# A change to a kernel

A Trainium2 kernel in raw Bass. Each change is traced through the code before it is run; then its result is given, and at the end why.

## The inputs

From the reference program:

~~~python
kernel_name = 'mk_lm_tower_d1_tok_ids512_r4_a87ce0'
~~~

The reference program's inputs, by name, type and shape:

~~~text
x: int32 [16, 128]
L0_tok_emb_2: float32 [25000, 128]
L0_tok_emb_3: float32 [25000, 128]
L0_tok_emb_4: float32 [25000, 128]
L0_tok_proj_w: float32 [128, 384]
L0_tok_proj_b: float32 [128]
L0_attn_Wq: float32 [128, 128]
L0_attn_bq: float32 [128]
L0_attn_Wk: float32 [128, 128]
L0_attn_bk: float32 [128]
L0_attn_Wv: float32 [128, 128]
L0_attn_bv: float32 [128]
L0_attn_Wo: float32 [128, 128]
L0_attn_bo: float32 [128]
L0_ffn_gate_weight: float32 [1, 128, 8]
L0_ffn_experts: float32 [8, 128, 128]
~~~

## The kernel

This version passes the check below. Parts that the changes do not touch are left out, as marked.

~~~python
from contextlib import ExitStack
import concourse.bass as bass
from concourse import mybir
F32 = mybir.dt.float32
BF16 = mybir.dt.bfloat16
F16 = mybir.dt.float16
I32 = mybir.dt.int32
U32 = mybir.dt.uint32
ALU = mybir.AluOpType
ACT = mybir.ActivationFunctionType
AX = mybir.AxisListType
P = 128
T, S, D = 16, 128, 128
H = 8
HD = D // H
NG = 3
VOCAB = 25000
E = 8
CAP = S // E
SUPER = 4
TPS = 4
SPT = P // T
SPS = SPT * TPS
SINKHORN_ITERS = 8
LN_EPS = 1e-5
GATE_EPS = 1e-6
ROUND = float(3 * 2 ** 22)
NO_ROW = float(2 ** 20)
UP = 64.0
WINDOW = 4
W_PROJ = 0
W_V = W_PROJ + NG * D
W_O = W_V + D
W_Q = W_O + D
W_K = W_Q + D
W_GATE = W_K + D
W_BIAS = W_GATE + E
W_ALL = W_BIAS + 4
C_IDENT = 0
C_GROUP = C_IDENT + P
C_COS = C_GROUP + 8
C_SIN = C_COS + T
C_ALL_OF_ROW = C_SIN + T
C_ROW_OF = C_ALL_OF_ROW + P
C_LATER = C_ROW_OF + T
C_SLOT = C_LATER + P
C_ALL = C_SLOT + CAP
class Chain:
    def __init__(self, eng, sem, per=0):
        self.eng, self.sem, self.per, self.n = eng, sem, per, 0
    def begin(self):
        self.n = 0
    def step(self, ins, k=0):
        self.n += 1
        ins.then_inc(self.sem, 1)
        self.eng.wait_ge(self.sem, k * self.per + self.n)
def wait_freed(eng, sem, count):
    if not (isinstance(count, int) and count == 0):
        eng.wait_ge(sem, count)
def lm_layer(nc, x_win, emb_2, emb_3, emb_4, weights, experts, bias_rows, consts, rope, pick, edge, out):
    with ExitStack() as ctx:
        def sb(name, shape, dt=F32):
            return ctx.enter_context(nc.sbuf_tensor(name, shape, dt))
        def sem(name):
            return ctx.enter_context(nc.semaphore(name))
        def halves(name, shape):
            return [sb(name + "_hi", shape, F16), sb(name + "_lo", shape, F16)]
# ... lines 68 to 95 left out
        QT = sb("QT", [P, 2, SPS, T], F16)
        KT = halves("KT", [P, SPS, T])
        V1 = halves("V1", [P, TPS, H, HD + 1])
        Qx = sb("Qx", [P, 2, SPS, H, T], F16)
        smax = sb("smax", [P, SPS])
        prob = sb("prob", [P, SPS, T])
        PT = sb("PT", [P, 2, TPS * H, T], F16)
# ... lines 103 to 107 left out
        x2 = sb("x2", [P, TPS, D])
        x2T = halves("x2T", [P, T, S])
# ... lines 110 to 115 left out
        KA = sb("KA", [P, P])
        KAT = sb("KAT", [P, P])
        R = sb("R", [P, T])
# ... lines 119 to 124 left out
        G = sb("G", [P, P])
# ... lines 126 to 141 left out
        bank = [ctx.enter_context(nc.psum_tensor(f"bank{n}", [P, 512], F32)) for n in range(8)]
        PV, HX, QB, KB, VB, SB, PB = (0, 1), 2, 3, 4, 5, 6, 7
        EMBT = (*PV, QB, KB)
        h2_dram = nc.dram_tensor("h2_scratch", (S * T, D), F32, kind="Internal").ap()
        x2_dram = nc.dram_tensor("x2_scratch", (S * T, D), F32, kind="Internal").ap()
        ident = c_sb[:, C_IDENT:C_IDENT + P]
        group = c_sb[:, C_GROUP:C_GROUP + 8]
# ... lines 149 to 168 left out
        q_hi, k_hi, v_hi, q_lo, k_lo, v_lo = (sem(n) for n in ("q_hi", "k_hi", "v_hi", "q_lo", "k_lo", "v_lo"))
        qx_v, qx_a = sem("qx_v"), sem("qx_a")
        scores_done, shifted, probs_ready = sem("scores_done"), sem("shifted"), sem("probs_ready")
        PT_done, PT_hi, PT_lo, px_v, px_a = (sem(n) for n in ("PT_done", "PT_hi", "PT_lo", "px_v", "px_a"))
        pv_done, attn_ready, attnT_done, attnT_hi, attnT_lo = (
            sem(n) for n in ("pv_done", "attn_ready", "attnT_done", "attnT_hi", "attnT_lo"))
        wo_done, h2_ready, x2_ready, x2_ready_a, x2T_done, x2T_hi, x2T_lo = (
            sem(n) for n in ("wo_done", "h2_ready", "x2_ready", "x2_ready_a", "x2T_done", "x2T_hi", "x2T_lo"))
# ... lines 177 to 183 left out
            sem(n) for n in ("scaled_ready", "rowsumB_done", "top_step", "m_ready", "later_done"))
        slot_ready, wg_ready, slotT_done, onehot_ready = (
            sem(n) for n in ("slot_ready", "wg_ready", "slotT_done", "onehot_ready"))
        xg_done, xg_hi, xg_lo, ohT_done, ohT_copied = (
            sem(n) for n in ("xg_done", "xg_hi", "xg_lo", "ohT_done", "ohT_copied"))
        yT_done, yT_copied, y_done, y_hi, y_lo, scat_done, res_ready = (
            sem(n) for n in ("yT_done", "yT_copied", "y_done", "y_hi", "y_lo", "scat_done", "res_ready"))
        gate_ready, split_done, out_stored = sem("gate_ready"), sem("split_done"), sem("out_stored")
        MASKS_V = 6
        LN_TILES_V = 2
        LN_H, LN_H2, LN_BOTH = slice(0, TPS), slice(TPS, 2 * TPS), slice(0, 2 * TPS)
        CHUNK = 4
        NCH = T // CHUNK
        Y_BANK = (4, 2)
        block = ctx.enter_context(nc.Block())
        @block.sync
        def _(sp):
            sp.dma_start(xi[:, :, :], x_win).then_inc(x_in, 16)
            sp.dma_start(edge_sb[:, :, :], edge).then_inc(x_in, 16)
# ... lines 203 to 209 left out
            with sp.Fori(0, SUPER) as k:
                rows = bass.ds(k * (TPS * P), TPS * P)
                sp.wait_ge(h2_ready, k + 1)
                sp.dma_start(h2_dram[rows, :].rearrange("(i p) d -> p i d", p=P), h2[:, :, :]).then_inc(h2_stored, 16)
                sp.wait_ge(x2_ready, k + 1)
                sp.wait_ge(x2_ready_a, k + 1)
                sp.dma_start(x2_dram[rows, :].rearrange("(i p) d -> p i d", p=P), x2[:, :, :]).then_inc(x2_stored, 16)
            sp.wait_ge(x2_stored, 16 * SUPER)
            sp.dma_start(x2s[:, :, :], x2_dram.rearrange("(s t) d -> s t d", t=T)).then_inc(x2s_in, 16)
            sp.wait_ge(h2_stored, 16 * SUPER)
            sp.dma_start(h2s[:, :, :], h2_dram.rearrange("(s t) d -> s t d", t=T)).then_inc(h2s_in, 16)
            for c in range(NCH):
# ... lines 222 to 226 left out
        def _(pool):
            tables = (emb_2, emb_3, emb_4)
            def gather(k):
# ... lines 230 to 232 left out
                for i, n in order:
# ... lines 234 to 241 left out
                    pool.indirect_dma_start(
                        emb[:, i, n, :], None, tables[n],
                        bass.IndirectOffsetOnAxis(ap=idx_all[:, tile, n:n + 1], axis=0),
                        bounds_check=VOCAB - 1, oob_is_err=False).then_inc(gathered[i], 16)
            def add_bo(k):
                pool.wait_ge(h_ready, k + 1)
                pool.tensor_tensor(hb[:, k * TPS:(k + 1) * TPS, :], h[:, :, :],
                                   brow[:, 2:3, :].to_broadcast([P, TPS, D]), ALU.add).then_inc(hb_done, 1)
# ... lines 250 to 263 left out
        def _(act):
            def guess_rstd(n, cols):
                act.wait_ge(var_ready, n + 1)
                act.activation(log_var[:, cols], var_eps[:, cols], ACT.Ln).then_inc(ln_log, 1)
                act.wait_ge(ln_log, n + 1)
                act.activation(rstd0[:, cols], log_var[:, cols], ACT.Exp, scale=-0.5).then_inc(rstd0_ready, 1)
            def apply(n, cols, src, dst, ready):
                act.wait_ge(shift_ready, n + 1)
                for i in range(LN_TILES_V, TPS):
                    at = cols.start + i
                    ins = act.activation(dst[:, i, :], src[:, i, :], ACT.Identity, bias=shift_by[:, at:at + 1],
                                         scale=rstd[:, at:at + 1])
                ins.then_inc(ready, 1)
            def apply_h2(n, k):
                wait_freed(act, x2_stored, k * 16)
                apply(n, LN_H2, h2, x2, x2_ready_a)
            def embed(k, tiles):
                for i in tiles:
                    act.wait_ge(embT_done, k * TPS + i + 1)
                    if not (isinstance(k, int) and k == 0):
                        act.wait_ge(proj_done, (k - 1) * TPS + i + 1)
                    act.activation(embT[0][:, i, :], bank[EMBT[i]][:, 0:NG * D], ACT.Copy).then_inc(embT_hi, 1)
            def copy_h(k):
                act.wait_ge(proj_done, TPS * (k + 1))
                wait_freed(act, hb_done, k)
                act.activation(h[:, :, :], bank[HX][:, :].rearrange("p (i d) -> p i d", d=D), ACT.Copy,
                               scale=1 / UP).then_inc(h_ready, 1)
            def copy_xnT(k):
                act.wait_ge(xnT_done, k + 1)
                wait_freed(act, v_done, k)
                act.activation(xnT[0][:, :, :], bank[HX][:, :].rearrange("p (s t) -> p s t", t=T),
                               ACT.Copy).then_inc(xnT_hi, 1)
            def take_q(k):
                act.wait_ge(q_done, k + 1)
                wait_freed(act, qx_v, k)
                act.activation(QT[:, 0, :, :].rearrange("p s t -> p t s"), bank[QB][:, :].rearrange("p (t s) -> p t s", t=T),
                               ACT.Copy).then_inc(q_hi, 1)
            def take_k(k):
                act.wait_ge(k_done, k + 1)
                wait_freed(act, scores_done, k)
                act.activation(KT[0][:, :, :].rearrange("p s t -> p t s"), bank[KB][:, :].rearrange("p (t s) -> p t s", t=T),
                               ACT.Copy).then_inc(k_hi, 1)
            def mask_q(k):
                act.wait_ge(q_lo, k + 1)
                for g in range(MASKS_V, H):
                    ins = act.activation(Qx[:, :, :, g, :], QT[:, :, :, :], ACT.Copy, scale=group[:, g:g + 1])
                ins.then_inc(qx_a, 1)
            def take_v(k):
                act.wait_ge(v_done, k + 1)
                wait_freed(act, pv_done, k)
                act.activation(V1[0][:, :, :, 0:HD], bank[VB][:, :].rearrange("p (i g d) -> p i g d", i=TPS, d=HD),
                               ACT.Copy).then_inc(v_hi, 1)
            def exps(k):
                act.wait_ge(shifted, k + 1)
                act.activation(prob[:, :, :], prob[:, :, :], ACT.Exp, scale=1 / UP ** 2).then_inc(probs_ready, 1)
            def take_p(k):
                act.wait_ge(PT_done, k + 1)
                wait_freed(act, px_v, k)
                act.activation(PT[:, 0, :, :], bank[PB][:, :].rearrange("p (a t) -> p a t", t=T), ACT.Copy).then_inc(PT_hi, 1)
            def mask_p(k):
                act.wait_ge(PT_lo, k + 1)
                for g in range(MASKS_V, SPT):
                    ins = act.activation(Px[:, :, :, g, :], PT[:, :, :, :], ACT.Copy, scale=group[:, g:g + 1])
                ins.then_inc(px_a, 1)
            def copy_attnT(k):
                act.wait_ge(attnT_done, k + 1)
                act.activation(attnT[0][:, :, :], bank[SB][:, :].rearrange("p (i d) -> p i d", d=D),
                               ACT.Copy).then_inc(attnT_hi, 1)
            def copy_x2T(k):
                act.wait_ge(x2T_done, k + 1)
                dst = x2T[0][:, :, k * SPS:(k + 1) * SPS] if isinstance(k, int) else x2T[0][:, :, bass.ds(k * SPS, SPS)]
                act.activation(dst.rearrange("p t s -> p s t"), bank[VB][:, :].rearrange("p (s t) -> p s t", t=T),
                               ACT.Copy).then_inc(x2T_hi, 1)
            act.preload_act_table_set("natural_log_exp_and_others")
            act.wait_ge(w_in, 16)
            act.activation(w_h[0][:, :], w_sb[:, 0:W_BIAS], ACT.Copy, scale=UP).then_inc(w_hi, 1)
            act.wait_ge(brow_in, 16)
            act.activation(brow_h[0][:, :, :], brow[:, :, :], ACT.Copy, scale=UP).then_inc(w_hi, 1)
            def take_rope(n, j):
                act.wait_ge(rope_mm, 4 * n + j + 1)
                act.activation((wq_rot, wk_rot)[n][0][:, :, 32 * j:32 * j + 32],
                               bank[4 + j][:, :].rearrange("p (t c) -> p t c", c=32), ACT.Copy,
                               scale=HD ** -0.5 if n == 0 else 1.0).then_inc(rope_hi, 1)
            for j in range(4):
                take_rope(0, j)
            act.wait_ge(brotT_done, 1)
            act.activation(b_rotT[0][0:2 * T, :], bank[VB][0:2 * T, 0:D], ACT.Copy).then_inc(brotT_hi, 1)
            embed(0, range(TPS))
            copy_h(0)
            take_rope(1, 0)
            guess_rstd(0, LN_H)
            take_rope(1, 1)
            apply(0, LN_H, h, xn, xn_ready_a)
            take_rope(1, 2)
            take_rope(1, 3)
            copy_xnT(0)
            take_q(0)
            take_k(0)
            mask_q(0)
            take_v(0)
            embed(1, range(TPS))
            copy_h(1)
            guess_rstd(1, LN_H)
            exps(0)
            apply(1, LN_H, h, xn, xn_ready_a)
            def supertile(k, before, a_next, emb_next):
                if a_next:
                    copy_xnT(k + 1)
                take_p(k)
                if before:
                    copy_x2T(k - 1)
                mask_p(k)
                if a_next:
                    take_q(k + 1)
                    take_k(k + 1)
                    mask_q(k + 1)
                    take_v(k + 1)
                copy_attnT(k)
                if emb_next:
                    embed(k + 2, range(TPS))
                    copy_h(k + 2)
                guess_rstd(k + 2, LN_BOTH if emb_next else LN_H2)
                if emb_next:
                    apply(k + 2, LN_H, h, xn, xn_ready_a)
                if a_next:
                    exps(k + 1)
                apply_h2(k + 2, k)
            supertile(0, False, True, True)
            with act.Fori(1, SUPER - 2) as k:
                supertile(k, True, True, True)
            act.wait_ge(exp_in, 16)
            act.activation(exp_h[0][:, :, :], exp_sb[:, :, :], ACT.Copy, scale=UP).then_inc(exp_hi, 1)
            supertile(SUPER - 2, True, True, False)
            supertile(SUPER - 1, True, False, False)
            copy_x2T(SUPER - 1)
            act.wait_ge(x2s_in, 16)
            act.activation(x2s_h[0][:, :, :], x2s[:, :, :], ACT.Copy).then_inc(x2s_hi, 1)
            for step in range(NCH + 2):
                if step < NCH:
                    c = step
                    act.wait_ge(xg_done, c + 1)
                    if c >= 2:
                        act.wait_ge(yT_done, c - 1)
                    act.activation(xg[0][:, c % 2, :, :, :].rearrange("p e b j -> p b e j"),
                                   bank[0][:, :].rearrange("p (b e j) -> p b e j", b=CHUNK, e=E), ACT.Copy).then_inc(xg_hi, 1)
                    act.wait_ge(ohT_done, c + 1)
                    act.activation(onehotT[:, c * CHUNK:(c + 1) * CHUNK, :],
                                   bank[6 + c % 2][:, 0:256].bitcast(F16).rearrange("p (b s) -> p b s", b=CHUNK),
                                   ACT.Copy).then_inc(ohT_copied, 1)
                if 1 <= step <= NCH:
                    c = step - 1
                    act.wait_ge(yT_done, c + 1)
                    act.activation(yT[:, c % 2, :, :, :].rearrange("p b e j -> p e b j"),
                                   bank[3][:, :].rearrange("p (e b j) -> p e b j", b=CHUNK, e=E), ACT.Copy).then_inc(yT_copied, 1)
                if 2 <= step:
                    c = step - 2
# ... lines 420 to 422 left out
                    act.activation(y[0][:, c % 2, :, :], bank[Y_BANK[c % 2]][:, :].rearrange("p (b d) -> p b d", b=CHUNK),
                                   ACT.Copy).then_inc(y_hi, 1)
        @block.tensor
        def _(pe):
            def product(dst, w, x, start=True, stop=True):
                pe.matmul(dst, w[0], x[0], start=start, stop=False)
                pe.matmul(dst, w[0], x[1], start=False, stop=False)
                return pe.matmul(dst, w[1], x[0], start=False, stop=stop)
            def bias(dst, n):
                for part in range(2):
                    pe.matmul(dst, mean_of[:, :], brow_h[part][:, n:n + 1, :].to_broadcast([P, TPS, D]),
                              start=(part == 0), stop=False)
            def rope(n, j):
                if n == 1:
                    pe.wait_ge(rope_lo, j + 1)
                rows, w0 = slice(32 * j, 32 * j + 32), (W_Q, W_K)[n]
                product(bank[4 + j][:, :], [w_h[part][rows, w0:w0 + D] for part in range(2)],
                        [rope_h[rows, part, :, :] for part in range(2)]).then_inc(rope_mm, 1)
            def turn(k, i):
                pe.wait_ge(gathered[i], (k + 1) * (16 * NG))
                if i < 2:
                    if not isinstance(k, int) or k > 1:
                        pe.wait_ge(attn_ready, k - 1)
                else:
                    wait_freed(pe, (q_lo, k_lo)[i - 2], k)
                for n in range(NG):
                    ins = pe.transpose(bank[EMBT[i]][:, n * D:(n + 1) * D], emb[:, i, n, :], ident)
                ins.then_inc(embT_done, 1)
            def project(k, i):
                if i == 0:
                    wait_freed(pe, xnT_lo, k)
                    bias(bank[HX][:, :], 0)
                pe.wait_ge(embT_hi, k * TPS + i + 1)
                pe.wait_ge(embT_lo, k * TPS + i + 1)
                for n in range(NG):
                    ins = product(bank[HX][:, i * D:(i + 1) * D],
                                  [embT[part][:, i, n * D:(n + 1) * D] for part in range(2)],
                                  [w_h[part][:, W_PROJ + n * D:W_PROJ + (n + 1) * D] for part in range(2)],
                                  start=False, stop=(i == TPS - 1 and n == NG - 1))
                ins.then_inc(proj_done, 1)
            def transpose_xn(k):
                pe.wait_ge(xn_ready, k + 1)
                pe.wait_ge(xn_ready_a, k + 1)
                for i in range(TPS):
                    ins = pe.transpose(bank[HX][:, i * D:(i + 1) * D], xn[:, i, :], ident)
                ins.then_inc(xnT_done, 1)
            def rotated(n, b, w, done):
                for part in range(2):
                    pe.matmul(bank[b][:, :], b_rotT[part][:, :], pick_sb[:, n, :], start=(part == 0), stop=False)
                for t in range(T):
                    ins = product(bank[b][:, t * SPS:(t + 1) * SPS], [w[part][:, t, :] for part in range(2)],
                                  [xnT[part][:, :, t] for part in range(2)], start=False, stop=(t == T - 1))
                ins.then_inc(done, 1)
            def query_key(k):
                pe.wait_ge(xnT_hi, k + 1)
                pe.wait_ge(xnT_lo, k + 1)
                rotated(0, QB, wq_rot, q_done)
                rotated(1, KB, wk_rot, k_done)
            def value(k):
                wait_freed(pe, v_lo, k)
                if not isinstance(k, int) or k > 1:
                    pe.wait_ge(x2T_hi, k - 1)
                    pe.wait_ge(x2T_lo, k - 1)
                bias(bank[VB][:, :], 1)
                for i in range(TPS):
                    ins = product(bank[VB][:, i * D:(i + 1) * D],
                                  [xnT[part][:, i * SPT:(i + 1) * SPT, :].rearrange("p s t -> p (s t)") for part in range(2)],
                                  [w_h[part][:, W_V:W_V + D] for part in range(2)], start=False, stop=(i == TPS - 1))
                ins.then_inc(v_done, 1)
            def scores(k):
                pe.wait_ge(k_lo, k + 1)
                pe.wait_ge(qx_v, k + 1)
                pe.wait_ge(qx_a, k + 1)
                wait_freed(pe, attnT_lo, k)
                for s in range(SPS):
                    ins = product(bank[SB][:, s * T:(s + 1) * T],
                                  [Qx[:, part, s, :, :].rearrange("p g t -> p (g t)") for part in range(2)],
                                  [KT[part][:, s, :] for part in range(2)])
                ins.then_inc(scores_done, 1)
            def transpose_x2(k):
                pe.wait_ge(x2_ready, k + 1)
                pe.wait_ge(x2_ready_a, k + 1)
                if isinstance(k, int) and k == SUPER - 1:
                    pe.wait_ge(x2T_hi, k)
                    pe.wait_ge(x2T_lo, k)
                else:
                    pe.wait_ge(v_lo, k + 2)
                for i in range(TPS):
                    ins = pe.transpose(bank[VB][:, i * D:(i + 1) * D], x2[:, i, :], ident)
                ins.then_inc(x2T_done, 1)
            def transpose_prob(k):
                pe.wait_ge(probs_ready, k + 1)
                wait_freed(pe, h2_ready, k)
                for i in range(TPS):
                    ins = pe.transpose(bank[PB][:, i * P:(i + 1) * P],
                                       prob[:, i * SPT:(i + 1) * SPT, :].rearrange("p s t -> p (s t)"), ident)
                ins.then_inc(PT_done, 1)
            def weigh_v(k):
                pe.wait_ge(px_v, k + 1)
                pe.wait_ge(px_a, k + 1)
                pe.wait_ge(v_lo, k + 1)
                for i in range(TPS):
                    for g in range(H):
                        at = ((i % 2) * H + g) * (HD + 1)
                        ins = product(bank[PV[i // 2]][:, at:at + HD + 1],
                                      [Px[:, part, i * H + g, :, :].rearrange("p s t -> p (s t)") for part in range(2)],
                                      [V1[part][:, i, g, :] for part in range(2)])
                ins.then_inc(pv_done, 1)
            def transpose_attn(k):
                pe.wait_ge(attn_ready, k + 1)
                for i in range(TPS):
                    ins = pe.transpose(bank[SB][:, i * D:(i + 1) * D], attn[:, i, :], ident)
                ins.then_inc(attnT_done, 1)
            def project_out(k):
                pe.wait_ge(attnT_hi, k + 1)
                pe.wait_ge(attnT_lo, k + 1)
                for i in range(TPS):
                    ins = product(bank[PB][:, i * D:(i + 1) * D], [attnT[part][:, i, :] for part in range(2)],
                                  [w_h[part][:, W_O:W_O + D] for part in range(2)])
                ins.then_inc(wo_done, 1)
            pe.wait_ge(w_lo, 1)
            pe.wait_ge(rope_in, 16)
            for j in range(4):
                rope(0, j)
            pe.wait_ge(c_in, 16)
            pe.wait_ge(setup_done, 1)
            pe.wait_ge(rope_lo, 2)
            pe.transpose(bank[VB][0:2 * T, 0:D], b_rot[:, :, :].rearrange("p n t -> p (n t)"), ident).then_inc(brotT_done, 1)
            pe.wait_ge(w_lo, 2)
            for i in range(TPS):
# ... lines 553 to 558 left out
                rope(1, j)
            transpose_xn(0)
            pe.wait_ge(rope_lo, 8)
            pe.wait_ge(pick_in, 16)
            query_key(0)
            value(0)
            for i in range(TPS):
                turn(1, i)
            scores(0)
            for i in range(TPS):
                project(1, i)
            def supertile(k, before, a_next, emb_next):
                if a_next:
                    transpose_xn(k + 1)
                transpose_prob(k)
                if before:
                    transpose_x2(k - 1)
                if a_next:
                    query_key(k + 1)
                weigh_v(k)
                if a_next:
                    value(k + 1)
                transpose_attn(k)
                if emb_next:
                    for i in range(TPS):
                        turn(k + 2, i)
                project_out(k)
                if emb_next:
                    for i in range(TPS):
                        project(k + 2, i)
                if a_next:
                    scores(k + 1)
            supertile(0, False, True, True)
            with pe.Fori(1, SUPER - 2) as k:
                supertile(k, True, True, True)
            supertile(SUPER - 2, True, True, False)
            supertile(SUPER - 1, True, False, False)
            transpose_x2(SUPER - 1)
            pe.wait_ge(x2T_hi, SUPER)
            pe.wait_ge(x2T_lo, SUPER)
            for b in range(T):
                ins = product(bank[0][:, b * E:(b + 1) * E], [x2T[part][:, b, :] for part in range(2)],
                              [w_h[part][:, W_GATE:W_GATE + E] for part in range(2)])
            ins.then_inc(logits_done, 1)
            pe.wait_ge(ka_ready, 1)
            pe.transpose(bank[1][:, 0:P], KA[:, :], ident).then_inc(kaT_done, 1)
            with pe.Fori(0, SINKHORN_ITERS - 1) as n:
                pe.wait_ge(r_ready, n + 1)
                pe.matmul(bank[2][:, 0:T], KA[:, :], R[:, :], start=True, stop=True).then_inc(colsum_done, 1)
                pe.wait_ge(c_ready, n + 1)
                pe.matmul(bank[3][:, 0:T], KAT[:, :], Cj[:, :], start=True, stop=True).then_inc(rowsum_done, 1)
            pe.wait_ge(r_ready, SINKHORN_ITERS)
            pe.matmul(bank[2][:, 0:T], KA[:, :], R[:, :], start=True, stop=True).then_inc(colsum_done, 1)
            pe.wait_ge(scaled_ready, 1)
            pe.matmul(bank[3][:, 0:P], scaled[:, :], KAT[:, :], start=True, stop=True).then_inc(rowsumB_done, 1)
            pe.wait_ge(split_done, 1)
            pe.wait_ge(m_ready, 1)
            pe.matmul(bank[4][:, 0:P], later_bf[:, :], M_bf[:, :], start=True, stop=True).then_inc(later_done, 1)
            pe.wait_ge(slot_ready, 1)
            pe.transpose(bank[5][:, 0:P], slot[:, :], ident).then_inc(slotT_done, 1)
            pe.wait_ge(wg_ready, 1)
            pe.transpose(bank[6][:, 0:P], wgate[:, :], ident).then_inc(slotT_done, 1)
            pe.wait_ge(split_done, 1)
            pe.wait_ge(x2s_hi, 1)
# ... lines 623 to 644 left out
            def apply_experts(c):
                pe.wait_ge(xg_hi, c + 1)
                pe.wait_ge(xg_lo, c + 1)
                if c >= 1:
                    pe.wait_ge(yT_copied, c)
                w = CHUNK * CAP
                for e in range(E):
                    ins = product(bank[3][:, e * w:(e + 1) * w], [exp_h[part][:, e, :] for part in range(2)],
                                  [xg[part][:, c % 2, e, :, :] for part in range(2)])
                ins.then_inc(yT_done, 1)
            def turn_y(c):
                pe.wait_ge(yT_copied, c + 1)
                if c >= 2:
                    pe.wait_ge(y_lo, c - 1)
                for b in range(CHUNK):
                    ins = pe.transpose(bank[Y_BANK[c % 2]][:, b * P:(b + 1) * P],
                                       yT[:, c % 2, b, :, :].rearrange("p e j -> p (e j)"), ident)
                ins.then_inc(y_done, 1)
            def scatter(c):
                pe.wait_ge(y_hi, c + 1)
                pe.wait_ge(y_lo, c + 1)
                pe.wait_ge(ohT_copied, c + 1)
                if c >= 1:
                    pe.wait_ge(res_ready, c)
                for b in range(CHUNK):
                    for part in range(2):
                        ins = pe.matmul(bank[5][:, b * D:(b + 1) * D], onehotT[:, c * CHUNK + b, :],
                                        y[part][:, c % 2, b, :], start=(part == 0), stop=(part == 1))
                ins.then_inc(scat_done, 1)
# ... lines 674 to 683 left out
        def _(dve):
            ids = Chain(dve, ids_step)
            def mod_vocab(v):
                ids.step(dve.tensor_scalar(quot[:, :], v, 1.0 / VOCAB, 0.5 / VOCAB - 0.5, ALU.mult, ALU.add))
                ids.step(dve.tensor_scalar(quot[:, :], quot[:, :], ROUND, -ROUND, ALU.add, ALU.add))
                ids.step(dve.scalar_tensor_tensor(v, quot[:, :], -float(VOCAB), v, ALU.mult, ALU.add))
            def emit(n):
                dve.tensor_tensor(idx_all[:, :, n], gram[:, n, :], edge_sb[:, n, :], ALU.add).then_inc(idx_ready, 1)
            def shift_in(dst, prev, byte):
                ids.step(dve.scalar_tensor_tensor(dst, prev, 64.0, byte, ALU.mult, ALU.add))
            dve.wait_ge(x_in, 32)
# ... lines 695 to 726 left out
            ins.then_inc(setup_done, 1)
            def ln_stats(src, cols):
                for i in range(TPS):
                    ins = dve.bn_stats(stats[:, cols.start + i, :], src[:, i, :])
                return ins
            def ln_variance(n, cols):
                even, odd = stats[:, cols, 1], stats[:, cols, 4]
                dve.wait_ge(ln_step, n * LN_STEPS + 1)
                dve.tensor_tensor(mean[:, cols], even, odd, ALU.add)
                dve.tensor_tensor(mdiff[:, cols], even, odd, ALU.subtract)
                dve.tensor_tensor(var_eps[:, cols], stats[:, cols, 2], stats[:, cols, 5], ALU.add).then_inc(ln_step, 1)
                dve.wait_ge(ln_step, n * LN_STEPS + 2)
                dve.tensor_scalar(mean[:, cols], mean[:, cols], 0.5, None, ALU.mult)
                dve.tensor_scalar(var_eps[:, cols], var_eps[:, cols], 1.0 / D, LN_EPS, ALU.mult, ALU.add)
                dve.scalar_tensor_tensor(mdiff[:, cols], mdiff[:, cols], 0.25, mdiff[:, cols], ALU.mult, ALU.mult)\
                    .then_inc(ln_step, 1)
                dve.wait_ge(ln_step, n * LN_STEPS + 3)
                dve.tensor_tensor(var_eps[:, cols], var_eps[:, cols], mdiff[:, cols], ALU.add).then_inc(var_ready, 1)
            def ln_refine(n, cols):
                dve.wait_ge(rstd0_ready, n + 1)
                dve.scalar_tensor_tensor(nwt[:, cols], rstd0[:, cols], -0.5, rstd0[:, cols], ALU.mult, ALU.mult)\
                    .then_inc(ln_step, 1)
                dve.wait_ge(ln_step, n * LN_STEPS + 4)
                dve.tensor_tensor(nwt[:, cols], nwt[:, cols], var_eps[:, cols], ALU.mult).then_inc(ln_step, 1)
                dve.wait_ge(ln_step, n * LN_STEPS + 5)
                dve.scalar_tensor_tensor(rstd[:, cols], nwt[:, cols], 1.5, rstd0[:, cols], ALU.add, ALU.mult)\
                    .then_inc(ln_step, 1)
                dve.wait_ge(ln_step, n * LN_STEPS + 6)
                dve.scalar_tensor_tensor(shift_by[:, cols], mean[:, cols], -1.0, rstd[:, cols], ALU.mult, ALU.mult)\
                    .then_inc(shift_ready, 1)
            def ln_apply(cols, src, dst, ready):
                for i in range(LN_TILES_V):
                    at = cols.start + i
                    ins = dve.tensor_scalar(dst[:, i, :], src[:, i, :], mean[:, at:at + 1], rstd[:, at:at + 1],
                                            ALU.subtract, ALU.mult)
                ins.then_inc(ready, 1)
            LN_STEPS = 6
            def low(dst, src, hi, hi_ready, count, ready):
                dve.wait_ge(hi_ready, count)
                dve.tensor_tensor(dst, src, hi, ALU.subtract).then_inc(ready, 1)
            def embed(k, tiles):
                for i in tiles:
                    low(embT[1][:, i, :], bank[EMBT[i]][:, 0:NG * D], embT[0][:, i, :], embT_hi,
                        k * TPS + i + 1, embT_lo)
            def stats_h(k):
                dve.wait_ge(h_ready, k + 1)
                ln_stats(h, LN_H).then_inc(ln_step, 1)
            def take_xnT(k):
                low(xnT[1][:, :, :], bank[HX][:, :].rearrange("p (s t) -> p s t", t=T), xnT[0][:, :, :], xnT_hi, k + 1, xnT_lo)
            def take_q(k):
                wait_freed(dve, qx_a, k)
                low(QT[:, 1, :, :].rearrange("p s t -> p t s"), bank[QB][:, :].rearrange("p (t s) -> p t s", t=T),
                    QT[:, 0, :, :].rearrange("p s t -> p t s"), q_hi, k + 1, q_lo)
            def mask_q(k, heads):
                dve.wait_ge(q_lo, k + 1)
                wait_freed(dve, scores_done, k)
                for g in heads:
                    ins = dve.tensor_scalar(Qx[:, :, :, g, :], QT[:, :, :, :], group[:, g:g + 1], None, ALU.mult)
                if MASKS_V - 1 in heads:
                    ins.then_inc(qx_v, 1)
            def take_k(k):
                low(KT[1][:, :, :].rearrange("p s t -> p t s"), bank[KB][:, :].rearrange("p (t s) -> p t s", t=T),
                    KT[0][:, :, :].rearrange("p s t -> p t s"), k_hi, k + 1, k_lo)
            def take_v(k):
                low(V1[1][:, :, :, 0:HD], bank[VB][:, :].rearrange("p (i g d) -> p i g d", i=TPS, d=HD),
                    V1[0][:, :, :, 0:HD], v_hi, k + 1, v_lo)
            def maximum(k):
                dve.wait_ge(scores_done, k + 1)
                dve.tensor_reduce(smax[:, :], bank[SB][:, :].rearrange("p (s t) -> p s t", t=T), AX.X, ALU.max)\
                    .then_inc(max_done, 1)
            def subtract_max(k):
                dve.wait_ge(max_done, k + 1)
                dve.tensor_tensor(prob[:, :, :], bank[SB][:, :].rearrange("p (s t) -> p s t", t=T),
                                  smax[:, :].unsqueeze(2).to_broadcast([P, SPS, T]), ALU.subtract).then_inc(shifted, 1)
            def take_p(k):
                wait_freed(dve, px_a, k)
                low(PT[:, 1, :, :], bank[PB][:, :].rearrange("p (a t) -> p a t", t=T), PT[:, 0, :, :], PT_hi, k + 1, PT_lo)
            def mask_p(k, positions):
                dve.wait_ge(PT_lo, k + 1)
                for g in positions:
                    ins = dve.tensor_scalar(Px[:, :, :, g, :], PT[:, :, :, :], group[:, g:g + 1], None, ALU.mult)
                if MASKS_V - 1 in positions:
                    ins.then_inc(px_v, 1)
            def normalise(k):
                dve.wait_ge(pv_done, k + 1)
                o = [bank[PV[n]][:, 0:2 * H * (HD + 1)].rearrange("p (a d) -> p a d", d=HD + 1) for n in range(2)]
                for n in range(2):
                    ins = dve.reciprocal(rden[:, n, :], o[n][:, :, HD])
                ins.then_inc(rden_done, 1)
                dve.wait_ge(rden_done, k + 1)
                for n in range(2):
                    ins = dve.tensor_tensor(attn[:, 2 * n:2 * n + 2, :].rearrange("p i (g d) -> p (i g) d", d=HD),
                                            o[n][:, :, 0:HD], rden[:, n, :].unsqueeze(2).to_broadcast([P, 2 * H, HD]),
                                            ALU.mult)
                ins.then_inc(attn_ready, 1)
            def take_attnT(k):
                low(attnT[1][:, :, :], bank[SB][:, :].rearrange("p (i d) -> p i d", d=D), attnT[0][:, :, :],
                    attnT_hi, k + 1, attnT_lo)
            def residual(k, emb_next):
                dve.wait_ge(wo_done, k + 1)
                dve.wait_ge(hb_done, k + 1)
                wait_freed(dve, h2_stored, k * 16)
                wait_freed(dve, x2_stored, k * 16)
                src = hb[:, k * TPS:(k + 1) * TPS, :] if isinstance(k, int) else hb[:, bass.ds(k * TPS, TPS), :]
                dve.scalar_tensor_tensor(h2[:, :, :], bank[PB][:, :].rearrange("p (i d) -> p i d", d=D), 1 / UP ** 2, src,
                                         ALU.mult, ALU.add).then_inc(h2_ready, 1)
                dve.wait_ge(h2_ready, k + 1)
                ins = ln_stats(h2, LN_H2)
                if not emb_next:
                    ins.then_inc(ln_step, 1)
            def take_rope(n, j):
                dve.wait_ge(rope_hi, 4 * n + j + 1)
                w = (wq_rot, wk_rot)[n]
                dve.scalar_tensor_tensor(w[1][:, :, 32 * j:32 * j + 32],
                                         bank[4 + j][:, :].rearrange("p (t c) -> p t c", c=32),
                                         HD ** -0.5 if n == 0 else 1.0,
                                         w[0][:, :, 32 * j:32 * j + 32], ALU.mult, ALU.subtract).then_inc(rope_lo, 1)
# ... lines 844 to 849 left out
            stats_h(0)
            ln_variance(0, LN_H)
            take_rope(1, 0)
            ln_refine(0, LN_H)
            ln_apply(LN_H, h, xn, xn_ready)
            for j in range(1, 4):
                take_rope(1, j)
            take_xnT(0)
            take_q(0)
            mask_q(0, range(MASKS_V))
            take_k(0)
            take_v(0)
            embed(1, range(TPS))
            maximum(0)
            subtract_max(0)
            stats_h(1)
            ln_variance(1, LN_H)
            ln_refine(1, LN_H)
            ln_apply(LN_H, h, xn, xn_ready)
            def take_x2T(k):
                cols = slice(k * SPS, (k + 1) * SPS) if isinstance(k, int) else bass.ds(k * SPS, SPS)
                low(x2T[1][:, :, cols].rearrange("p t s -> p s t"), bank[VB][:, :].rearrange("p (s t) -> p s t", t=T),
                    x2T[0][:, :, cols].rearrange("p t s -> p s t"), x2T_hi, k + 1, x2T_lo)
            def supertile(k, before, a_next, emb_next):
                if a_next:
                    take_xnT(k + 1)
                take_p(k)
                mask_p(k, range(MASKS_V))
                if before:
                    take_x2T(k - 1)
                if a_next:
                    take_q(k + 1)
                    mask_q(k + 1, range(MASKS_V))
                normalise(k)
                if a_next:
                    take_k(k + 1)
                take_attnT(k)
                if a_next:
                    take_v(k + 1)
                if emb_next:
                    embed(k + 2, range(TPS))
                residual(k, emb_next)
                if emb_next:
                    stats_h(k + 2)
                cols = LN_BOTH if emb_next else LN_H2
                ln_variance(k + 2, cols)
                if a_next:
                    maximum(k + 1)
                ln_refine(k + 2, cols)
                if emb_next:
                    ln_apply(LN_H, h, xn, xn_ready)
                if a_next:
                    subtract_max(k + 1)
                ln_apply(LN_H2, h2, x2, x2_ready)
            supertile(0, False, True, True)
            with dve.Fori(1, SUPER - 2) as k:
                supertile(k, True, True, True)
            dve.wait_ge(exp_hi, 1)
            dve.scalar_tensor_tensor(exp_h[1][:, :, :].rearrange("p e d -> p (e d)"), exp_sb[:, :, :].rearrange("p e d -> p (e d)"),
                                     UP, exp_h[0][:, :, :].rearrange("p e d -> p (e d)"), ALU.mult,
                                     ALU.subtract).then_inc(exp_lo, 1)
            dve.tensor_copy(later_bf[:, :], c_sb[:, C_LATER:C_LATER + P])
            dve.tensor_copy(ident_h[:, :], ident).then_inc(split_done, 1)
            supertile(SUPER - 2, True, True, False)
            supertile(SUPER - 1, True, False, False)
            take_x2T(SUPER - 1)
            sink = Chain(dve, sink_step, per=1)
            dve.wait_ge(logits_done, 1)
            dve.tensor_scalar(KA[:, :], bank[0][:, 0:P], 1 / UP, GATE_EPS, ALU.mult, ALU.max).then_inc(ka_ready, 1)
            dve.wait_ge(ka_ready, 1)
            dve.memset(R[:, :], 1.0).then_inc(r_ready, 1)
            dve.wait_ge(kaT_done, 1)
            dve.tensor_copy(KAT[:, :], bank[1][:, 0:P]).then_inc(kb_ready, 1)
            with dve.Fori(0, SINKHORN_ITERS - 1) as n:
# ... lines 924 to 951 left out
            def one_hot(c):
                n = CHUNK * E
                dve.tensor_tensor(onehot[:, c * CHUNK:(c + 1) * CHUNK, :, :].rearrange("p b e j -> p (b e) j"),
                                  slotT[:, c * n:(c + 1) * n].unsqueeze(2).to_broadcast([P, n, CAP]),
                                  slot_no.unsqueeze(1).to_broadcast([P, n, CAP]), ALU.is_equal).then_inc(onehot_ready, 1)
# ... lines 957 to 1026 left out
def kernel(x, L0_tok_emb_2, L0_tok_emb_3, L0_tok_emb_4, L0_tok_proj_w, L0_tok_proj_b, L0_attn_Wq, L0_attn_bq,
# ... lines 1028 to 1031 left out
    def swap_halves(b):
        return np.asarray(b).reshape(H, 2, HD // 2)[:, ::-1].reshape(D)
# ... lines 1034 to 1051 left out
    args = [nc.dram_tensor(n, a.shape, mybir.dt.from_np(a.dtype), kind="ExternalInput").ap() for n, a in arrays.items()]
    args.append(nc.dram_tensor("out", (T, S, D), F32, kind="ExternalOutput").ap())
# ... lines 1054 to 1056 left out
~~~

## The check

Each version is built for the chip and then run in the instruction-level simulator with its race detector on. The run must end, and the outputs must be finite and agree with the reference within bounds. A version can fail by a data race, a semaphore race, a deadlock, NaN or inf, wrong values, a read of memory that it has not written, or a refusal by the build. The simulator fills memory that was never written with NaN and refuses most reads of bytes that still belong to an earlier tile. The race detector takes semaphore waits and drains, with what follows from them, as order. Queue order serves between TensorE's matmuls and transposes, except in the row-tile case below; on another engine it does not order a compute instruction's write after an earlier compute instruction's read, whatever the distance. It also counts as data races, when nothing orders them, two engines on one PSUM bank and 32-partition quadrant, reads included; two matmuls from different row tiles of one tiling mode into one bank and quadrant; and two Pool instructions in which different Q7 cores both read or both write the same 16 partitions, the cores being counted from each operand's start partition. A wait on an engine's compute instruction covers its earlier compute instructions. Most reads of SBUF or PSUM bytes last written under another tensor's name are refused, padding included.

## Change 1, to the kernel above

~~~diff
--- before.py
+++ after.py
@@ -190,6 +190,7 @@
             sem(n) for n in ("yT_done", "yT_copied", "y_done", "y_hi", "y_lo", "scat_done", "res_ready"))
         gate_ready, split_done, out_stored = sem("gate_ready"), sem("split_done"), sem("out_stored")
         MASKS_V = 6
+        MASKS_QV = 5
         LN_TILES_V = 2
         LN_H, LN_H2, LN_BOTH = slice(0, TPS), slice(TPS, 2 * TPS), slice(0, 2 * TPS)
         CHUNK = 4
@@ -303,11 +304,10 @@
                 wait_freed(act, scores_done, k)
                 act.activation(KT[0][:, :, :].rearrange("p s t -> p t s"), bank[KB][:, :].rearrange("p (t s) -> p t s", t=T),
                                ACT.Copy).then_inc(k_hi, 1)
-            def mask_q(k):
+            def mask_q(k, heads):
                 act.wait_ge(q_lo, k + 1)
-                for g in range(MASKS_V, H):
-                    ins = act.activation(Qx[:, :, :, g, :], QT[:, :, :, :], ACT.Copy, scale=group[:, g:g + 1])
-                ins.then_inc(qx_a, 1)
+                for g in heads:
+                    act.activation(Qx[:, :, :, g, :], QT[:, :, :, :], ACT.Copy, scale=group[:, g:g + 1]).then_inc(qx_a, 1)
             def take_v(k):
                 act.wait_ge(v_done, k + 1)
                 wait_freed(act, pv_done, k)
@@ -332,7 +332,7 @@
             def copy_x2T(k):
                 act.wait_ge(x2T_done, k + 1)
                 dst = x2T[0][:, :, k * SPS:(k + 1) * SPS] if isinstance(k, int) else x2T[0][:, :, bass.ds(k * SPS, SPS)]
-                act.activation(dst.rearrange("p t s -> p s t"), bank[VB][:, :].rearrange("p (s t) -> p s t", t=T),
+                act.activation(dst.rearrange("p t s -> p s t"), bank[PB][:, :].rearrange("p (s t) -> p s t", t=T),
                                ACT.Copy).then_inc(x2T_hi, 1)
             act.preload_act_table_set("natural_log_exp_and_others")
             act.wait_ge(w_in, 16)
@@ -359,26 +359,27 @@
             copy_xnT(0)
             take_q(0)
             take_k(0)
-            mask_q(0)
+            mask_q(0, range(MASKS_QV, H))
             take_v(0)
             embed(1, range(TPS))
+            exps(0)
+            take_p(0)
             copy_h(1)
             guess_rstd(1, LN_H)
-            exps(0)
+            mask_p(0)
             apply(1, LN_H, h, xn, xn_ready_a)
-            def supertile(k, before, a_next, emb_next):
-                if a_next:
-                    copy_xnT(k + 1)
-                take_p(k)
-                if before:
-                    copy_x2T(k - 1)
-                mask_p(k)
+            copy_xnT(1)
+            def rest(k, before, a_next, emb_next):
                 if a_next:
                     take_q(k + 1)
                     take_k(k + 1)
-                    mask_q(k + 1)
+                    mask_q(k + 1, range(MASKS_QV, H - 1))
                     take_v(k + 1)
+                if before:
+                    copy_x2T(k - 1)
                 copy_attnT(k)
+                if a_next:
+                    mask_q(k + 1, range(H - 1, H))
                 if emb_next:
                     embed(k + 2, range(TPS))
                     copy_h(k + 2)
@@ -387,14 +388,20 @@
                     apply(k + 2, LN_H, h, xn, xn_ready_a)
                 if a_next:
                     exps(k + 1)
+                if emb_next:
+                    copy_xnT(k + 2)
                 apply_h2(k + 2, k)
-            supertile(0, False, True, True)
+            def supertile(k, a_next, emb_next):
+                take_p(k)
+                mask_p(k)
+                rest(k, True, a_next, emb_next)
+            rest(0, False, True, True)
             with act.Fori(1, SUPER - 2) as k:
-                supertile(k, True, True, True)
+                supertile(k, True, True)
             act.wait_ge(exp_in, 16)
             act.activation(exp_h[0][:, :, :], exp_sb[:, :, :], ACT.Copy, scale=UP).then_inc(exp_hi, 1)
-            supertile(SUPER - 2, True, True, False)
-            supertile(SUPER - 1, True, False, False)
+            supertile(SUPER - 2, True, False)
+            supertile(SUPER - 1, False, False)
             copy_x2T(SUPER - 1)
             act.wait_ge(x2s_in, 16)
             act.activation(x2s_h[0][:, :, :], x2s[:, :, :], ACT.Copy).then_inc(x2s_hi, 1)
@@ -480,9 +487,6 @@
                 rotated(1, KB, wk_rot, k_done)
             def value(k):
                 wait_freed(pe, v_lo, k)
-                if not isinstance(k, int) or k > 1:
-                    pe.wait_ge(x2T_hi, k - 1)
-                    pe.wait_ge(x2T_lo, k - 1)
                 bias(bank[VB][:, :], 1)
                 for i in range(TPS):
                     ins = product(bank[VB][:, i * D:(i + 1) * D],
@@ -492,7 +496,7 @@
             def scores(k):
                 pe.wait_ge(k_lo, k + 1)
                 pe.wait_ge(qx_v, k + 1)
-                pe.wait_ge(qx_a, k + 1)
+                pe.wait_ge(qx_a, (k + 1) * (H - MASKS_QV))
                 wait_freed(pe, attnT_lo, k)
                 for s in range(SPS):
                     ins = product(bank[SB][:, s * T:(s + 1) * T],
@@ -503,12 +507,11 @@
                 pe.wait_ge(x2_ready, k + 1)
                 pe.wait_ge(x2_ready_a, k + 1)
                 if isinstance(k, int) and k == SUPER - 1:
-                    pe.wait_ge(x2T_hi, k)
-                    pe.wait_ge(x2T_lo, k)
+                    pe.wait_ge(h2_ready, k + 1)
                 else:
-                    pe.wait_ge(v_lo, k + 2)
+                    pe.wait_ge(PT_lo, k + 2)
                 for i in range(TPS):
-                    ins = pe.transpose(bank[VB][:, i * D:(i + 1) * D], x2[:, i, :], ident)
+                    ins = pe.transpose(bank[PB][:, i * D:(i + 1) * D], x2[:, i, :], ident)
                 ins.then_inc(x2T_done, 1)
             def transpose_prob(k):
                 pe.wait_ge(probs_ready, k + 1)
@@ -536,6 +539,7 @@
             def project_out(k):
                 pe.wait_ge(attnT_hi, k + 1)
                 pe.wait_ge(attnT_lo, k + 1)
+                wait_freed(pe, x2T_lo, k)
                 for i in range(TPS):
                     ins = product(bank[PB][:, i * D:(i + 1) * D], [attnT[part][:, i, :] for part in range(2)],
                                   [w_h[part][:, W_O:W_O + D] for part in range(2)])
@@ -565,17 +569,17 @@
             for i in range(TPS):
                 turn(1, i)
             scores(0)
-            for i in range(TPS):
-                project(1, i)
-            def supertile(k, before, a_next, emb_next):
-                if a_next:
-                    transpose_xn(k + 1)
+            project(1, 0)
+            project(1, 1)
+            transpose_prob(0)
+            project(1, 2)
+            project(1, 3)
+            def supertile(k, a_next, emb_next):
                 transpose_prob(k)
-                if before:
-                    transpose_x2(k - 1)
                 if a_next:
                     query_key(k + 1)
                 weigh_v(k)
+                transpose_x2(k - 1)
                 if a_next:
                     value(k + 1)
                 transpose_attn(k)
@@ -588,11 +592,24 @@
                         project(k + 2, i)
                 if a_next:
                     scores(k + 1)
-            supertile(0, False, True, True)
+                if emb_next:
+                    transpose_xn(k + 2)
+            weigh_v(0)
+            transpose_xn(1)
+            query_key(1)
+            value(1)
+            transpose_attn(0)
+            for i in range(TPS):
+                turn(2, i)
+            project_out(0)
+            for i in range(TPS):
+                project(2, i)
+            scores(1)
+            transpose_xn(2)
             with pe.Fori(1, SUPER - 2) as k:
-                supertile(k, True, True, True)
-            supertile(SUPER - 2, True, True, False)
-            supertile(SUPER - 1, True, False, False)
+                supertile(k, True, True)
+            supertile(SUPER - 2, True, False)
+            supertile(SUPER - 1, False, False)
             transpose_x2(SUPER - 1)
             pe.wait_ge(x2T_hi, SUPER)
             pe.wait_ge(x2T_lo, SUPER)
@@ -774,7 +791,7 @@
             def take_xnT(k):
                 low(xnT[1][:, :, :], bank[HX][:, :].rearrange("p (s t) -> p s t", t=T), xnT[0][:, :, :], xnT_hi, k + 1, xnT_lo)
             def take_q(k):
-                wait_freed(dve, qx_a, k)
+                wait_freed(dve, qx_a, k * (H - MASKS_QV))
                 low(QT[:, 1, :, :].rearrange("p s t -> p t s"), bank[QB][:, :].rearrange("p (t s) -> p t s", t=T),
                     QT[:, 0, :, :].rearrange("p s t -> p t s"), q_hi, k + 1, q_lo)
             def mask_q(k, heads):
@@ -782,7 +799,7 @@
                 wait_freed(dve, scores_done, k)
                 for g in heads:
                     ins = dve.tensor_scalar(Qx[:, :, :, g, :], QT[:, :, :, :], group[:, g:g + 1], None, ALU.mult)
-                if MASKS_V - 1 in heads:
+                if MASKS_QV - 1 in heads:
                     ins.then_inc(qx_v, 1)
             def take_k(k):
                 low(KT[1][:, :, :].rearrange("p s t -> p t s"), bank[KB][:, :].rearrange("p (t s) -> p t s", t=T),
@@ -856,36 +873,32 @@
                 take_rope(1, j)
             take_xnT(0)
             take_q(0)
-            mask_q(0, range(MASKS_V))
+            mask_q(0, range(MASKS_QV))
             take_k(0)
             take_v(0)
             embed(1, range(TPS))
             maximum(0)
             subtract_max(0)
+            take_p(0)
             stats_h(1)
             ln_variance(1, LN_H)
+            mask_p(0, range(MASKS_V))
             ln_refine(1, LN_H)
             ln_apply(LN_H, h, xn, xn_ready)
             def take_x2T(k):
                 cols = slice(k * SPS, (k + 1) * SPS) if isinstance(k, int) else bass.ds(k * SPS, SPS)
-                low(x2T[1][:, :, cols].rearrange("p t s -> p s t"), bank[VB][:, :].rearrange("p (s t) -> p s t", t=T),
+                low(x2T[1][:, :, cols].rearrange("p t s -> p s t"), bank[PB][:, :].rearrange("p (s t) -> p s t", t=T),
                     x2T[0][:, :, cols].rearrange("p t s -> p s t"), x2T_hi, k + 1, x2T_lo)
-            def supertile(k, before, a_next, emb_next):
-                if a_next:
-                    take_xnT(k + 1)
-                take_p(k)
-                mask_p(k, range(MASKS_V))
-                if before:
-                    take_x2T(k - 1)
+            def rest(k, before, a_next, emb_next):
                 if a_next:
                     take_q(k + 1)
-                    mask_q(k + 1, range(MASKS_V))
+                    mask_q(k + 1, range(MASKS_QV))
                 normalise(k)
                 if a_next:
                     take_k(k + 1)
+                if before:
+                    take_x2T(k - 1)
                 take_attnT(k)
-                if a_next:
-                    take_v(k + 1)
                 if emb_next:
                     embed(k + 2, range(TPS))
                 residual(k, emb_next)
@@ -901,17 +914,25 @@
                 if a_next:
                     subtract_max(k + 1)
                 ln_apply(LN_H2, h2, x2, x2_ready)
-            supertile(0, False, True, True)
+            def supertile(k, a_next, emb_next):
+                take_v(k)
+                if a_next:
+                    take_xnT(k + 1)
+                take_p(k)
+                mask_p(k, range(MASKS_V))
+                rest(k, True, a_next, emb_next)
+            take_xnT(1)
+            rest(0, False, True, True)
             with dve.Fori(1, SUPER - 2) as k:
-                supertile(k, True, True, True)
+                supertile(k, True, True)
             dve.wait_ge(exp_hi, 1)
             dve.scalar_tensor_tensor(exp_h[1][:, :, :].rearrange("p e d -> p (e d)"), exp_sb[:, :, :].rearrange("p e d -> p (e d)"),
                                      UP, exp_h[0][:, :, :].rearrange("p e d -> p (e d)"), ALU.mult,
                                      ALU.subtract).then_inc(exp_lo, 1)
             dve.tensor_copy(later_bf[:, :], c_sb[:, C_LATER:C_LATER + P])
             dve.tensor_copy(ident_h[:, :], ident).then_inc(split_done, 1)
-            supertile(SUPER - 2, True, True, False)
-            supertile(SUPER - 1, True, False, False)
+            supertile(SUPER - 2, True, False)
+            supertile(SUPER - 1, False, False)
             take_x2T(SUPER - 1)
             sink = Chain(dve, sink_step, per=1)
             dve.wait_ge(logits_done, 1)
~~~

### Trace

1. The diff in order.
 - New `MASKS_QV = 5`: ACT masks query heads 5..7 with one `qx_a` increment each; DVE masks 0..4 with one `qx_v`.
 - ACT `copy_x2T` reads `bank[PB]` (7) instead of VB (4).
 - ACT prologue gains `exps(0)`, `take_p(0)`, `mask_p(0)`, `copy_xnT(1)`; `rest` moves `copy_x2T`, splits `mask_q`, and ends with `copy_xnT(k + 2)`.
 - PE `value` loses its `x2T_hi`/`x2T_lo` waits; `scores` waits `(k + 1) * 3`.
 - PE `transpose_x2` writes PB, with `PT_lo` or `h2_ready` as guard; `project_out` gains `wait_freed(pe, x2T_lo, k)`.
 - PE order: `transpose_prob(0)` between projections, `weigh_v(0)` early, `transpose_xn(k + 2)` at the end of a supertile.
 - DVE: `qx_a` wait scaled by 3, `take_p(0)`/`mask_p(0)` in the prologue, `take_x2T` on PB, `take_v(k)` at the head of supertile k.

2. Trip counts. `Fori(1, SUPER - 2)` runs k = 1 only, then come 2 and 3. `transpose_xn`: 0, 1, 2 before the loop, 3 inside it. ACT `copy_xnT`: 0, 1, then 2 in `rest(0)` and 3 in the loop. DVE `take_xnT`: 0, 1, then 2 and 3 in supertiles 1 and 2. `take_v` on DVE: 0, then 1, 2, 3. `take_p`, `mask_p` and `transpose_prob`: 0 in the prologue, then 1..3. `x2T`: 0, 1, 2 in supertiles 1..3, then 3. All three sides agree.

3. Can PB be overwritten while still read? Supertile 1: `transpose_prob(1)` waits `h2_ready` 1, so `residual(0)` has read PB. `transpose_x2(0)` waits `PT_lo` 2; DVE gives that after `PT_hi` 2, so both readers of prob 1 are finished. `project_out(1)` waits `x2T_lo` 1, given after `x2T_hi` 1. For `transpose_x2(3)`, `h2_ready` 4 follows the last residual read. Supertile 3's `transpose_x2(2)` takes the else branch, `PT_lo` 4, which `take_p(3)` gives. The first use, `transpose_prob(0)`, comes after PE passed `pe.wait_ge(rope_lo, 8)`, so the rope's bank 7 reads are over. ACT and DVE never read one prob or x2 transpose in PB together, because `low` waits for the hi copy.

4. Does `value` still have what it needs in VB? With x2 gone, VB holds only v from `value(0)` to the end of the tower. `value(2)` waits `v_lo` 2, given by DVE `take_v(1)` after `v_hi` 2. The removed waits guarded x2 in VB only. V1: ACT's hi write waits `pv_done` k, and DVE's lo write follows it through `v_hi`; `weigh_v(k)` waits `v_lo` k + 1. After the tower, `bank[4]` is reused, but `weigh_v(3)` already required `v_lo` 4.

5. `qx_a`: tile 0 reaches 3, tile 1 reaches 6, tile 3 reaches 12. `scores(0)` waits 3; `take_q(1)` waits `1 * 3`. `qx_v` is raised once, since `MASKS_QV - 1` = 4 lies in `range(5)`. Is QT half 0 overwritten by ACT `take_q(1)` while ACT's own head 7 mask reads it? ACT order alone would not do, yet `take_q(1)` waits `q_done` 2, from `query_key(1)`, which PE issues after `scores(0)` with its `qx_a` 3. DVE's masks are covered by `qx_v`. Qx itself: `q_lo` 2 follows `q_done` 2, which follows `scores(0)`, the reader. These increments come from one engine in order, and tile 1's cannot arrive before PE has passed the wait for 3.

6. PT and Px. ACT `take_p(1)` overwrites what ACT `mask_p(0)` read: `PT_done` 2 follows `weigh_v(0)`, which waited `px_a` 1. DVE's write waits `px_a` and `PT_hi`; `PT_hi` 2 follows `px_v` 1. Px is read by `weigh_v(0)` before `transpose_prob(1)` on PE, and `mask_p(1)` depends on the latter through `PT_lo` 2. The Trainium skill has TensorE matmuls start and complete in program order, so these PE links hold.

7. xn, xnT and HX. `copy_xnT(2)` waits `v_done` 2, so `value(1)` and the earlier `query_key(1)` have read xnT. `project(2, 0)` waits `xnT_lo` 2, so both readers of HX are through. `transpose_xn(2)` waits both xn semaphores at 3, after `copy_h(2)` read HX. Rewriting xn or h for tile 2 needs `proj_done` 12, behind `transpose_xn(1)` on PE and so behind both writers' apply. Splitting `project(1, ..)` around `transpose_prob(0)` leaves HX's accumulation alone, as that writes bank 7.

8. Embedding banks: `turn(2, 0)` waits `attn_ready` 1; `turn(2, 2)` waits `q_lo` 2, `turn(2, 3)` waits `k_lo` 2. `weigh_v(0)` now precedes `transpose_xn(1)` but follows `project(1, 3)`, whose `embT_lo` waits cover banks 0 and 1. SB: `transpose_attn(0)` waits `attn_ready` 1, later in DVE order than `subtract_max(0)`; `scores(1)` waits `attnT_lo` 1.

9. x2 and h2: `residual(1)` needs `wo_done` 2. PE issues `project_out(1)` after `transpose_x2(0)`, which waited both x2 semaphores. So the apply reads of h2 and the PE read of x2 are over before either is rewritten; the stores keep `h2_stored` and `x2_stored`. prob is rewritten by `subtract_max(1)` after `scores(1)`, behind `transpose_prob(0)`.

10. Does the prologue deadlock? `scores(0)` gives DVE its maximum and shift, ACT does `exps(0)`. PE completes `project(1, 1)` from embeds both engines did earlier, then `transpose_prob(0)`. ACT `take_p(0)`, DVE `take_p(0)`, `project(1, 3)`, `copy_h(1)`, `stats_h(1)`, `ln_variance(1)` follow. ACT `mask_p(0)` needs `PT_lo` 1, already given. Both masks free `weigh_v(0)`; applies free `transpose_xn(1)`, then `copy_xnT(1)` and `take_xnT(1)`.

11. `rest(0)`: `query_key(1)` feeds q and k; `value(1)` has `v_lo` 1; `normalise(0)` frees `transpose_attn(0)`; ACT copies attnT, then masks head 7 before embed, so `scores(1)` sees `qx_a` 6. `maximum(1)` waits on `scores(1)`, which waits on nothing later in DVE. `exps(1)` and `copy_xnT(2)` follow from `subtract_max(1)` and `transpose_xn(2)`.

12. Supertile 1: DVE `take_v(1)` has `v_hi` 2 already; `query_key(2)` gets `xnT_lo` 3 next. PE `weigh_v(1)`, `transpose_x2(0)`, `value(2)` need only earlier work. ACT takes v before `copy_x2T(0)`, while PE gives x2 first, which blocks nobody. DVE's `take_x2T(0)` precedes `take_attnT(1)` as on ACT. Supertile 2 drops the `emb_next` parts and supertile 3 also the `a_next` parts, on all sides alike. The gather waits are left out; relative order of `turn(2)` after `project(1)` is kept.

13. No fault was found. The riskiest new access is x2's transpose into PB, closed by the `PT_lo` wait before it and `wait_freed(pe, x2T_lo, k)` after it. The forecast is a pass; the remaining doubt is in the unseen Pool lines.

Verdict before the run: it passes the check (chance of passing: 89 in 100).

### Result

The version passed the check.

## Why change 1 passed

A near version deadlocked:

~~~text
DeadlockException: Deadlock detected!
simulate(): machine quiescent with 24 timeline(s) still parked — deadlock:
  core 0 I-225: parked on SemWait { wait: SyncWait { sync_type: semaphore, id: 125, ant_name: Some("embT_done"), wait_mode: sem_ge_imm, wait_value: Some(9), wait_reg: None }, receive_overhead_ns: 8 }
  core 0 I-2742: parked on SemWait { wait: SyncWait { sync_type: semaphore, id: 158, ant_name: Some("PT_hi"), wait_mode: sem_ge_imm, wait_value: Some(1), wait_reg: None }, receive_overhead_ns: 7 }
[cut]
~~~

From that version to this one:

~~~diff
--- before.py
+++ after.py
@@ -364,7 +364,7 @@
             embed(1, range(TPS))
             exps(0)
+            take_p(0)
             copy_h(1)
             guess_rstd(1, LN_H)
-            take_p(0)
             mask_p(0)
             apply(1, LN_H, h, xn, xn_ready_a)
~~~

The easiest place to break is the new prologue, where ACT and DVE each wait on the other. DVE issues `take_p(0)` before `stats_h(1)` and `ln_variance(1)`. Its `low` waits `PT_hi` 1, which only ACT's `take_p(0)` raises. ACT's `guess_rstd(1, LN_H)` waits `var_ready` 2, which only `ln_variance(1)` raises. ACT's `take_p(0)` placed before `copy_h(1)` and `guess_rstd(1, LN_H)` keeps this open. It needs `PT_done` 1 from `transpose_prob(0)`, which depends on `exps(0)` and on nothing later in ACT.

The near version has `take_p(0)` after `guess_rstd(1, LN_H)`: ACT waits for the variance and DVE for `PT_hi`. Its message shows `PT_hi` at `wait_value: Some(1)`, which fits DVE's `take_p(0)`. ACT's wait on `var_ready` is likely in the cut part. The wait on `embT_done` 9 is downstream: `turn(1, i)` brings the count to 8 and `turn(2, 0)` lies beyond the stuck prologue. Its owner is likely the Pool gather, whose waits are left out.

The rule comes from the code: each engine's block runs its waits in program order, so two waits crossed between two engines never end.

On a chip. No chip run of this version is shown, and a pass in the simulator leaves that open.

The trace in hindsight. The forecast was right. Step 10 decided it: it put ACT's `take_p(0)` and then DVE's `take_p(0)` before `copy_h(1)`, `stats_h(1)` and `ln_variance(1)`, the order the near version breaks. It did not name `guess_rstd(1, LN_H)` and its `var_ready` 2 wait, the other half of the crossing. Step 13 put the greatest risk in PB; that reuse holds by the lines it quotes.

Steps 1 and 4 name the wrong bank: `PV, HX, QB, KB, VB, SB, PB = (0, 1), 2, 3, 4, 5, 6, 7` makes VB bank 5, and bank 4 is KB. Step 4's argument still holds for `bank[5]`, which `slot` is later transposed into, because `weigh_v(3)` required `v_lo` 4. Step 1 also says that the ACT prologue gains `exps(0)`, which was already there and only moves ahead of `copy_h(1)`, and that `rest` ends with `copy_xnT(k + 2)`, which `apply_h2(k + 2, k)` follows. The other counts agree: `qx_a` 3, 6 and 12, `v_lo` 2 for `value(2)`, `PT_lo` 2 and 4, `proj_done` 12, `xnT_lo` 2.

The pass settles, for the simulator, the doubt left in steps 12 and 13 about the unseen gather waits.

To carry over. When work is moved into a software-pipelined prologue on several engines, list each engine's waits in program order and check, for every hi/lo hand-over, that the producer's step does not stand behind a wait which the consumer meets only after that hand-over.
